# A change to a kernel

A Trainium2 kernel in raw Bass. Each change is traced through the code before it is run; then its result is given, and at the end why.

## The inputs

The reference program's inputs, by name, type and shape:

~~~text
L0_attn_x: float32 [2, 1024, 512]
L0_attn_Wq: float32 [512, 512]
L0_attn_bq: float32 [512]
L0_attn_Wk: float32 [512, 512]
L0_attn_bk: float32 [512]
L0_attn_Wv: float32 [512, 512]
L0_attn_bv: float32 [512]
L0_attn_Wo: float32 [512, 512]
L0_attn_bo: float32 [512]
L0_ffn_gate_w: float32 [1792, 512]
L0_ffn_gate_su: float32 [1792, 4]
L0_ffn_gate_sv: float32 [4, 512]
L0_ffn_up_w: float32 [1792, 512]
L0_ffn_up_su: float32 [1792, 4]
L0_ffn_up_sv: float32 [4, 512]
L0_ffn_down_w: float32 [512, 1792]
L0_ffn_down_su: float32 [512, 4]
L0_ffn_down_sv: float32 [4, 1792]
L1_attn_in_proj_w: float32 [10304, 512]
L1_attn_conv_weight: float32 [6144, 4]
L1_attn_conv_bias: float32 [6144]
L1_attn_dt_bias: float32 [64]
L1_attn_A_log: float32 [64]
L1_attn_D: float32 [64]
L1_attn_norm_weight: float32 [4096]
L1_attn_out_proj_w: float32 [512, 4096]
L1_ffn_w_gate_up: float32 [2752, 512]
L1_ffn_w_down: float32 [512, 1376]
~~~

## The kernel

This version passes the check below. Parts that the changes do not touch are left out, as marked.

~~~python
from contextlib import ExitStack
import concourse.bass as bass
from concourse import mybir
ALU = mybir.AluOpType
ACT = mybir.ActivationFunctionType
AX = mybir.AxisListType
F32 = mybir.dt.float32
F32R = mybir.dt.float32r
BF16 = mybir.dt.bfloat16
B, L, D = 2, 1024, 512
P = 128
TT = L // P
KT = D // P
HALF = 512
EPS = 1e-5
NEG = -1e30
AH, HD = 32, 16
QUAD = 4
NQ = AH // QUAD
VW = HD + 1
ROWS = 3 * HD
NF0 = 1792 // P
NF1 = (1376 + P - 1) // P
RANK = 4
MH, MP, MN, MG, MK = 64, 64, 128, 8, 4
HPG = MH // MG
GI = HPG * MP
XT = GI // P
CT = XT + 2
UNITS = 2 * MG
CPH = HALF // P
PROJ_AT = [(0, 1), (2,), (3, 4), (5,)]
SPLIT_AT = {1: (0, 1), 2: (2,), 3: (3, 4), 4: (5,)}
W_PER_G = CT + KT + XT
PROJ_PER_B = 2 * CT * MG
START = 1
ATT, PROJ, FFN0, STEPS_DT, MAMBA, FFN1, PHASES = range(7)
POST, PRE = range(2)
def build(nc, x, w_attn, qk_bias, bv, bo, w_ffn0, lr0, lr0_const, w_ffn1,
          w_mamba, w_dt, conv_par, dt_bias, a_log, d_skip, out):
    ctx = ExitStack()
    with ctx:
        def sb(name, shape, dt=F32, stack=ctx):
            return stack.enter_context(nc.sbuf_tensor(name, shape, dt))
        def sem(name):
            return ctx.enter_context(nc.semaphore(name))
        banks = ctx.enter_context(nc.psum_tensor("banks", [P, 8, HALF], F32))
        bank = [banks[:, i, :] for i in range(8)]
        X = sb("X", [P, TT, D])
        Y = sb("Y", [P, TT, D])
# ... lines 51 to 55 left out
        after = sb("after", [P, P])
# ... lines 57 to 64 left out
        shift = sb("shift", [P, 2, TT])
        with ExitStack() as s:
            xn = sb("xn", [P, 2, D], stack=s)
        with ExitStack() as s:
            V = sb("V", [P, TT, AH, VW], stack=s)
            with ExitStack() as s2:
                stack_q = [sb("stack_q0", [P, QUAD, L], F32R, stack=s2)]
                stack_k = [sb("stack_k0", [P, QUAD, L], F32R, stack=s2)]
# ... lines 73 to 84 left out
                rsum = sb("rsum", [P, CPH, QUAD], stack=s2)
                with ExitStack() as s3:
                    wv_raw = sb("wv_raw", [P, KT, D], stack=s3)
                    wv_hi = sb("wv_hi", [P, KT, D], F32R, stack=s3)
                    wv_lo = sb("wv_lo", [P, KT, D], F32R, stack=s3)
                    bv_sb = sb("bv_sb", [P, D], stack=s3)
                with ExitStack() as s3:
                    stack_q.append(sb("stack_q1", [P, QUAD, L], F32R, stack=s3))
                    stack_k.append(sb("stack_k1", [P, QUAD, L], F32R, stack=s3))
        with ExitStack() as s:
            sb("under_values", [P, TT, AH, VW], stack=s)
            wo_raw = sb("wo_raw", [P, KT, D], stack=s)
            wo_hi = sb("wo_hi", [P, KT, D], F32R, stack=s)
            wo_lo = sb("wo_lo", [P, KT, D], F32R, stack=s)
            bo_sb = sb("bo_sb", [P, D], stack=s)
        with ExitStack() as s:
            sb("under_xn_2", [P, 2, D], stack=s)
            f_raw = [sb(f"f_raw{i}", [P, 3, D], stack=s) for i in range(2)]
            f_hi = [sb(f"f_hi{i}", [P, 3, D], F32R, stack=s) for i in range(2)]
            f_lo = [sb(f"f_lo{i}", [P, 3, D], F32R, stack=s) for i in range(2)]
            f_lr = [sb(f"f_lr{i}", [RANK, 3 * P], stack=s) for i in range(2)]
            f_lrc = sb("f_lrc", [RANK, 3 * D], stack=s)
            sg = sb("sg", [P, 2, HALF], stack=s)
            hf = sb("hf", [P, 2, HALF], stack=s)
            h_hi = [sb(f"h_hi{i}", [P, L], F32R, stack=s) for i in range(2)]
            h_lo = [sb(f"h_lo{i}", [P, L], F32R, stack=s) for i in range(2)]
        with ExitStack() as s:
            EC, WE, ED, DTH, AHI, ALO = range(6)
            tab = sb("tab", [P, 6, TT, MH], stack=s)
            d_half = sb("d_half", [P, MH], stack=s)
            with ExitStack() as s2:
                m_raw = sb("m_raw", [P, 2, D], stack=s2)
                wx_hi = sb("wx_hi", [P, CT, D], F32R, stack=s2)
                wx_lo = sb("wx_lo", [P, CT, D], F32R, stack=s2)
                wg_hi = sb("wg_hi", [P, KT, D], F32R, stack=s2)
                wg_lo = sb("wg_lo", [P, KT, D], F32R, stack=s2)
                wy_hi = sb("wy_hi", [P, XT, D], F32R, stack=s2)
# ... lines 122 to 127 left out
                conv = [sb(f"conv{i}", [P, HALF], stack=s2) for i in range(2)]
                with ExitStack() as s3:
                    wdt_raw = sb("wdt_raw", [P, KT, MH], stack=s3)
                    wdt_hi = sb("wdt_hi", [P, KT, MH], F32R, stack=s3)
# ... lines 132 to 166 left out
        wv_in, wv_ready, v_used = sem("wv_in"), sem("wv_ready"), sem("v_used")
        wo_in, wo_ready, at_done, at_hi, at_free, o_done, o_free = (
            sem(n) for n in ("wo_in", "wo_ready", "at_done", "at_hi", "at_free", "o_done", "o_free"))
        wqk_in, wqk_ready, wqk_used = sem("wqk_in"), sem("wqk_ready"), sem("wqk_used")
        ring_done, ring_free = sem("ring_done"), sem("ring_free")
        part_hi_ready, part_lo_ready = sem("part_hi_ready"), sem("part_lo_ready")
        stacked = [sem("stacked0"), sem("stacked1")]
        ones_rows = sem("ones_rows")
        mx_ready, mask_built = sem("mx_ready"), sem("mask_built")
        mt_ready, mt_in = sem("mt_ready"), sem("mt_in")
        st_done = [sem("st_done0"), sem("st_done1")]
        exp_done = [sem("exp_done0"), sem("exp_done1")]
        masked = [sem("masked0"), sem("masked1")]
        pv_done, ot_ready, o_zero = sem("pv_done"), sem("ot_ready"), sem("o_zero")
        F = [{n: sem(f"{n}_{i}") for n in (
            "raw_in0", "raw_in1", "lr_const", "lr_done", "weff", "w_ready", "g_done", "u_done", "sg_done",
            "hf_done", "hi_done", "h_ready", "dn_done", "dn_used", "y_zero")}
            for i in range(2)]
        dt_turned_mm, dt_turned_ready = sem("dt_turned_mm"), sem("dt_turned_ready")
        dt_w_in, dt_w_ready, dt_mm, dt_sum, dt_soft, dt_a, dt_cs, dt_exp = (
            sem(n) for n in ("dt_w_in", "dt_w_ready", "dt_mm", "dt_sum", "dt_soft", "dt_a", "dt_cs", "dt_exp"))
        m_raw_in = [sem("m_raw_in0"), sem("m_raw_in1")]
        m_hi, m_split, cpar_in = sem("m_hi"), sem("m_split"), sem("cpar_in")
        gt_ready, m_zero = sem("gt_ready"), sem("m_zero")
        proj_done, gate_done = sem("proj_done"), sem("gate_done")
        pre_ready, conv_ready, cth_ready, xbc_ready = (
            sem(n) for n in ("pre_ready", "conv_ready", "cth_ready", "xbc_ready"))
        gate_th, gate_used = sem("gate_th"), sem("gate_used")
        xtr_done, x_tm_ready = sem("xtr_done"), sem("x_tm_ready")
        bc_done, bc_ready = sem("bc_done"), sem("bc_ready")
        au_ready, d_done, decay_ready, m_ready = (sem(n) for n in ("au_ready", "d_done", "decay_ready", "m_ready"))
# ... lines 198 to 208 left out
        def held(eng, semaphore, value):
            eng.wait_ge(semaphore, value)
            eng.sem_inc(held_waits, 1)
        def leave(eng, b, phase):
            eng.drain().then_inc(phase_end, 1)
        def enter(eng, b, phase):
            held(eng, phase_end, START + b * (5 * PHASES) + 5 * phase)
        STEPS = [(s, j) for s in range(2) for j in range(CPH * (s + 1))]
        PIECES = [(h, i, s, min((i + 1) * P - s * HALF, HALF), s == i // CPH)
                  for h in range(QUAD) for i in range(TT) for s in range(i // CPH + 1)]
        NS, NP = len(STEPS), len(PIECES)
        RING = 4 * (NQ // 2) + TT + NQ * (NP + 3)
        RING_BANKS = (4, 5, 7)
        STACKED = 16 * 6 * QUAD
        AHEAD = 6
# ... lines 224 to 258 left out
        ORDER = list(attention_order())
        def m_uses(last):
            uses = []
            for c in range(TT):
                s = c // CPH
                if not (last and s == 1):
                    uses += [("proj", s * CT + ft) for ft in PROJ_AT[c % CPH]]
                uses.append(("gate", c))
            return uses
        @block.sync
        def _(sp):
            sp.wait_ge(consts_ready, 1)
            with sp.Fori(0, B) as b:
                for h in range(2):
                    own = slice(h * CPH, (h + 1) * CPH)
                    held(sp, out_done[h], START + b * 16)
                    sp.dma_start(X[:, own, :], x[b].rearrange("(t p) d -> p t d", p=P)[:, own, :]
                                 ).then_inc(x_in[h], 16)
                enter(sp, b, ATT)
                def load_qk(f):
                    if f > 0:
                        held(sp, wqk_ready, b * 8 + 2 * f)
                        held(sp, part_lo_ready, b * 16 + 4 * f)
                    sp.dma_start(wqk_raw[:], w_attn[KT + 2 * f:KT + 2 * f + 2].rearrange("n p c -> p n c")
                                 ).then_inc(wqk_in, 16)
                    sp.dma_start(qk_b[:], qk_bias[f]).then_inc(wqk_in, 16)
                def stack(t):
# ... lines 286 to 290 left out
                    for h in range(QUAD):
                        src = slice(HD * (QUAD * par + h), HD * (QUAD * par + h + 1))
                        for dst, which, parts in ((stack_q[f % 2], 0, (part_hi, part_hi, part_lo)),
                                                  (stack_k[f % 2], 1, (part_hi, part_lo, part_hi))):
# ... lines 295 to 298 left out
                def put_maxima(t):
                    held(sp, mt_ready, b * NQ + t + 1)
                    for r, part in ((0, mt_hi), (1, mt_lo)):
                        at = 64 * (t % 2) + ROWS + r
                        sp.dma_start(stack_q[t // 2 % 2][at:at + 1, :, :].bitcast(F32),
                                     part[:].bitcast(F32)).then_inc(mt_in, 16)
                def ones_in(buf):
                    for row in (ROWS, ROWS + 1, 64 + ROWS, 64 + ROWS + 1):
                        sp.dma_start(stack_k[buf][row:row + 1, :, :].bitcast(F32), ones[0:QUAD * TT, :]
                                     ).then_inc(ones_rows, 16)
# ... lines 309 to 332 left out
                held(sp, pv_done, b * (NQ * NS) + (NQ - 2) * NS)
                sp.dma_start(wo_raw[:], w_attn[3 * KT:4 * KT].rearrange("n p c -> p n c")).then_inc(wo_in, 16)
                sp.dma_start(bo_sb[:], bo).then_inc(wo_in, 16)
                leave(sp, b, ATT)
                enter(sp, b, PROJ)
                leave(sp, b, PROJ)
                enter(sp, b, FFN0)
                def ffn_loads(i, w, n, lowrank):
                    f = F[i]
                    def load(p, par, first):
                        t = p * 2 + par
                        if not first:
                            held(sp, f["w_ready"], (b * n + t) * 3 - 3)
                        sp.dma_start(f_raw[par][:], w[t].rearrange("m p c -> p m c")).then_inc(f[f"raw_in{par}"], 16)
                        if lowrank:
                            sp.dma_start(f_lr[par][:], lr0[t]).then_inc(f[f"raw_in{par}"], 16)
                    load(0, 0, True)
                    load(0, 1, True)
                    with sp.Fori(1, n // 2) as p:
                        for par in range(2):
                            load(p, par, False)
                    if n % 2:
                        load(n // 2, 0, False)
                sp.dma_start(f_lrc[:], lr0_const).then_inc(F[0]["lr_const"], 16)
                ffn_loads(0, w_ffn0, NF0, True)
                leave(sp, b, FFN0)
                enter(sp, b, STEPS_DT)
                for dst, src in ((wdt_raw[:], w_dt), (dtb[:], dt_bias), (alog[:], a_log), (dsk[:], d_skip)):
                    sp.dma_start(dst, src).then_inc(dt_w_in, 16)
                leave(sp, b, STEPS_DT)
                def m_load(g, at, use, first=False):
                    if not first:
                        held(sp, m_split, b * (MG * W_PER_G) + use - 1)
                    sp.dma_start(m_raw[:, at % 2, :], w_mamba[g, at]).then_inc(m_raw_in[at % 2], 16)
                sp.dma_start(cpar[:], conv_par[0]).then_inc(cpar_in, 16)
                for n in range(CT):
                    m_load(0, n, n, n < 2)
                def m_group(g, last):
                    for n in range(CT, W_PER_G):
                        m_load(g, n, g * W_PER_G + n)
                    if not last:
                        for n in range(CT - 1):
                            m_load(g + 1, n, g * W_PER_G + (W_PER_G + n))
                        held(sp, conv_ready, b * PROJ_PER_B + g * (2 * CT) + 2 * CT)
                        held(sp, m_split, b * (MG * W_PER_G) + g * W_PER_G + W_PER_G)
                        sp.dma_start(cpar[:], conv_par[g + 1]).then_inc(cpar_in, 16)
                        m_load(g + 1, CT - 1, g * W_PER_G + (W_PER_G + CT - 1))
                with sp.Fori(0, MG - 1) as g:
                    m_group(g, False)
                m_group(MG - 1, True)
# ... lines 383 to 386 left out
                for h in range(2):
                    own = slice(h * CPH, (h + 1) * CPH)
                    held(sp, x_added, (b * 4 + 3) * TT + (h + 1) * CPH)
                    sp.dma_start(out[b].rearrange("(t p) d -> p t d", p=P)[:, own, :], X[:, own, :]
# ... lines 391 to 394 left out
        def _(pe):
            pe.wait_ge(consts_ready, 1)
            def three(dst, a_hi, a_lo, w_hi, w_lo, kt, first, last):
                pe.matmul(dst, a_hi(kt), w_hi(kt), start=first, stop=False)
                pe.matmul(dst, a_lo(kt), w_hi(kt), start=False, stop=False)
                return pe.matmul(dst, a_hi(kt), w_lo(kt), start=False, stop=last)
            def tokens(dst, i, w_hi, w_lo, cols=None):
                tok = slice(i * P, (i + 1) * P)
                for kt in range(KT):
                    r = three(dst, lambda k: xhi[:, k, tok], lambda k: xlo[:, k, tok],
                              lambda k: w_hi[:, k, :], lambda k: w_lo[:, k, :], kt, kt == 0, kt == KT - 1)
                return r
            def features(dst, w_hi, w_lo, s):
                tok = slice(s * HALF, (s + 1) * HALF)
                for kt in range(KT):
                    r = three(dst, lambda k: w_hi[:, k * P:(k + 1) * P], lambda k: w_lo[:, k * P:(k + 1) * P],
                              lambda k: xhi[:, k, tok], lambda k: xlo[:, k, tok], kt, kt == 0, kt == KT - 1)
                return r
            def norm_turn(e):
                for i in range(TT):
                    pe.wait_ge(xn_ready, e * TT + i + 1)
                    if i >= 2:
                        pe.wait_ge(xt_free, e * TT + i - 1)
                    for k in range(KT):
                        r = pe.transpose(bank[i % 2][:, k * P:(k + 1) * P], xn[:, i % 2, k * P:(k + 1) * P],
                                         ident[:])
                    r.then_inc(xt_done, 1)
                pe.wait_ge(xt_free, e * TT + TT)
            def ffn(b, i, n, lowrank):
                f = F[i]
                def factor(p, par, m, first=False):
                    t = p * 2 + par
                    if m == 0:
                        pe.wait_ge(f[f"raw_in{par}"], (b * ((n + 1 - par) // 2) + p) * 32 + 32)
                    dst = bank[4 + (3 * par + m) % 2]
                    if not (first and m < 2):
                        pe.wait_ge(f["weff"], (b * n + t) * 3 + m - 1)
                    if m < 2:
                        for k in range(KT):
                            r = pe.matmul(dst[:, k * P:(k + 1) * P],
                                          f_lrc[:, m * D + k * P:m * D + (k + 1) * P],
                                          f_lr[par][:, m * P:(m + 1) * P], start=True, stop=True,
                                          skip_group_check=True)
                    else:
                        r = pe.matmul(dst[:], f_lr[par][:, 2 * P:3 * P], f_lrc[:, 2 * D:3 * D],
                                      start=True, stop=True)
                    r.then_inc(f["lr_done"], 1)
                def gate(t, par, s, first=False):
                    if s == 0:
                        pe.wait_ge(f["w_ready"], (b * n + t) * 3 + 1)
                    if not first:
                        pe.wait_ge(f["hf_done"], (b * n + t) * 2 + s - 1)
                    features(bank[2 * s][:], f_hi[par][:, 0, :], f_lo[par][:, 0, :], s).then_inc(f["g_done"], 1)
                def up(t, par, s):
                    if s == 0:
                        pe.wait_ge(f["w_ready"], (b * n + t) * 3 + 2)
                    features(bank[2 * s + 1][:], f_hi[par][:, 1, :], f_lo[par][:, 1, :], s).then_inc(f["u_done"], 1)
                def down(t, par, i, first=False):
                    if i == 0:
                        pe.wait_ge(f["w_ready"], (b * n + t) * 3 + 3)
                    if i % CPH == 0:
                        pe.wait_ge(f["h_ready"], (b * n + t) * 2 + (i // CPH + 1))
                    for i in (i, i + 1):
                        if not (first and i < 2):
                            pe.wait_ge(f["dn_used"], (b * n + t) * TT + i - 1)
                        tok = slice(i * P, (i + 1) * P)
                        three(bank[6 + i % 2][:], lambda k: h_hi[par][:, tok], lambda k: h_lo[par][:, tok],
                              lambda k: f_hi[par][:, 2, :], lambda k: f_lo[par][:, 2, :], 0, True, True
                              ).then_inc(f["dn_done"], 1)
                def step(p, par, more2, more1, first=False):
                    t = p * 2 + par
                    for q in range(4):
                        if more2 and lowrank and q < 3:
                            factor(p + 1, par, q)
                        if more1:
                            (gate if q % 2 == 0 else up)(t + 1, 1 - par, q // 2)
                        down(t, par, 2 * q, first)
                if lowrank:
                    pe.wait_ge(f["lr_const"], b * 16 + 16)
                    for par in range(2):
                        for m in range(3):
                            factor(0, par, m, par == 0)
                for s in range(2):
                    gate(0, 0, s, True)
                    up(0, 0, s)
                step(0, 0, True, True, True)
                step(0, 1, True, True)
                with pe.Fori(1, (n - 2) // 2) as p:
                    for par in range(2):
                        step(p, par, True, True)
                for t in range((n - 2) // 2 * 2, n):
                    step(t // 2, t % 2, t + 2 < n, t + 1 < n)
            with pe.Fori(0, B) as b:
                norm_turn(b * 4)
                enter(pe, b, ATT)
# ... lines 490 to 598 left out
                for s in range(2):
                    tok = slice(s * HALF, (s + 1) * HALF)
                    for kt in range(KT):
                        r = three(bank[5 + s][0:MH, :], lambda k: wdt_hi[:, k, :], lambda k: wdt_lo[:, k, :],
# ... lines 603 to 609 left out
                def decay_sums():
                    pe.wait_ge(dt_a, b + 1)
                    for k, m in enumerate((upto, after, ones)):
                        pe.matmul(bank[5 + k][:], m[:], a_all[:].rearrange("p c h -> p (c h)"), start=True, stop=True
                                  ).then_inc(dt_cs, 1)
                def project(g, s, ft):
                    pe.wait_ge(m_split, b * (MG * W_PER_G) + g * W_PER_G + (ft + 1))
                    features(bank[ft % 2][:], wx_hi[:, ft, :], wx_lo[:, ft, :], s).then_inc(proj_done, 1)
                def bank_read(g, at, uses):
                    if at < 2:
                        pe.wait_ge(conv_ready, b * PROJ_PER_B + CT + g * (2 * CT))
                        pe.wait_ge(gate_used, START + (b * MG + g) * TT)
                        return
                    kind, n = uses[at - 2]
                    if kind == "proj":
                        pe.wait_ge(conv_ready, b * PROJ_PER_B + CT + g * (2 * CT) + (n + 1))
                    else:
                        pe.wait_ge(gate_used, START + (b * MG + g) * TT + (n + 1))
                def turn_out(it):
                    pe.wait_ge(yn_ready, START + it + 1)
                    for k in range(XT):
                        r = pe.transpose(bank[2][:, k * P:(k + 1) * P], yn[:, k * P:(k + 1) * P], ident[:])
                    r.then_inc(yt_done, 1)
                def project_out(it):
                    pe.wait_ge(yt_ready, START + it + 1)
                    for k in range(XT):
                        r = three(bank[3][:], lambda q: yt_hi[:, q, :], lambda q: yt_lo[:, q, :],
                                  lambda q: wy_hi[:, q, :], lambda q: wy_lo[:, q, :], k, k == 0, k == XT - 1)
                    r.then_inc(mo_done, 1)
                def decays(it):
                    pe.wait_ge(au_ready, it + 1)
                    pe.wait_ge(decay_ready, START + it)
                    for q in range(2):
                        h4 = slice(q * HPG // 2, (q + 1) * HPG // 2)
                        dst = bank[4 + q][:].rearrange("p (h l) -> p h l", l=P)
                        pe.matmul(dst, after_r[:], au_hi[:, h4, :], start=True, stop=False)
                        r = pe.matmul(dst, after_r[:], au_lo[:, h4, :], start=False, stop=True)
                    r.then_inc(d_done, 1)
# ... lines 648 to 736 left out
        def _(act):
            act.wait_ge(consts_ready, 1)
            def turned(src):
                return src.rearrange("p (k t) -> p k t", t=P)
            def normed_y(e):
                for i in range(TT):
                    if i % CPH == 0:
                        act.wait_ge(rstd_ready[POST], e * 2 + i // CPH + 1)
                    act.activation(Y[:, i, :], Y[:, i, :], ACT.Identity, scale=rstd[:, POST, i:i + 1],
                                   bias=shift[:, POST, i:i + 1]).then_inc(y_normed, 1)
            def normed_x(e):
                for i in range(TT + 1):
                    if i < TT:
                        if i % CPH == 0:
                            act.wait_ge(rstd_ready[PRE], e * 2 + i // CPH + 1)
                        if i >= 2:
                            act.wait_ge(xt_done, e * TT + i - 1)
                        act.activation(xn[:, i % 2, :], X[:, i, :], ACT.Identity, scale=rstd[:, PRE, i:i + 1],
                                       bias=shift[:, PRE, i:i + 1]).then_inc(xn_ready, 1)
                    if i > 0:
                        act.wait_ge(xt_done, e * TT + i)
                        act.copy(xhi[:, :, (i - 1) * P:i * P], turned(bank[(i - 1) % 2])).then_inc(xt_hi, 1)
            def ffn(b, i, n):
                f = F[i]
                def hidden(p, par, first=False):
                    for s in range(2):
                        it = (b * n + p * 2 + par) * 2 + s
                        act.wait_ge(f["g_done"], it + 1)
                        act.activation(sg[:, s, :], bank[2 * s], ACT.Silu).then_inc(f["sg_done"], 1)
                        act.wait_ge(f["hf_done"], it + 1)
                        if not first:
                            act.wait_ge(f["dn_done"], (b * n + p * 2 + par) * TT - TT)
                        act.copy(h_hi[par][:, s * HALF:(s + 1) * HALF], hf[:, s, :]).then_inc(f["hi_done"], 1)
                hidden(0, 0, True)
                hidden(0, 1, True)
                with act.Fori(1, n // 2) as p:
                    for par in range(2):
                        hidden(p, par)
                if n % 2:
                    hidden(n // 2, 0)
            with act.Fori(0, B) as b:
# ... lines 778 to 819 left out
                def split_hi(dst, n, g):
                    act.wait_ge(m_raw_in[n % 2], (b * (MG * W_PER_G // 2) + g * (W_PER_G // 2) + n // 2) * 16 + 16)
                    raw = m_raw[:, n % 2, :]
                    if n >= CT + KT:
                        col = CT * (MK + 1) + (n - CT - KT)
                        act.activation(raw, raw, ACT.Copy, scale=cpar[:, col:col + 1])
                        act.drain()
                    act.copy(dst, raw).then_inc(m_hi, 1)
                held(act, cpar_in, (b * MG + 1) * 16)
                for n in range(2):
# ... lines 830 to 845 left out
                def before_conv(src, pi, n, s, first=False):
                    ft, par = n % CT, n % 2
                    act.wait_ge(proj_done, pi + 1)
                    if not first:
                        act.wait_ge(xbc_ready, pi - 1)
                    if not s:
                        act.copy(carry[:, ft, :], src[:, HALF - MK + 1:HALF])
                    o = ft * (MK + 1)
                    act.activation(conv[par][:], src, ACT.Identity, scale=cpar[:, o + MK - 1:o + MK],
                                   bias=cpar[:, o + MK:o + MK + 1]).then_inc(pre_ready, 1)
                def conv_tanh(pi, n, s):
                    act.wait_ge(conv_ready, pi + 1)
                    act.activation(xbc[s][:, n % CT, :], conv[n % 2][:], ACT.Tanh, scale=0.5).then_inc(cth_ready, 1)
                def turned_hi(it):
                    act.wait_ge(yt_done, it + 1)
                    act.wait_ge(mo_done, START + it)
                    act.copy(yt_hi[:], turned(bank[2])).then_inc(yt_hi_ready, 1)
                def decay_exp(it):
                    act.wait_ge(d_done, START + it + 1)
                    act.wait_ge(intra_done, START + it)
                    act.activation(decay[:].rearrange("p (a h) l -> p a (h l)", a=2), banks[:, 4:6, :], ACT.Exp
                                   ).then_inc(decay_ready, 1)
# ... lines 868 to 871 left out
                    def more_splits(c):
                        if c == 0:
                            for k in range(2, KT):
                                split_hi(wg_hi[:, k, :], CT + k, g)
                        if c == 1:
                            for k in range(2, XT):
                                split_hi(wy_hi[:, k, :], CT + KT + k, g)
# ... lines 879 to 955 left out
        def _(dve):
# ... lines 957 to 975 left out
            def norm_lo(e):
                for i in range(TT):
                    dve.wait_ge(xt_hi, e * TT + i + 1)
                    dve.tensor_tensor(xlo[:, :, i * P:(i + 1) * P], bank[i % 2].rearrange("p (k t) -> p k t", t=P),
                                      xhi[:, :, i * P:(i + 1) * P].bitcast(F32), ALU.subtract).then_inc(xt_free, 1)
            def ffn(b, i, n, lowrank):
                f = F[i]
                def scale(p, par, m):
                    it = (b * n + p * 2 + par) * 3 + m
                    dve.wait_ge(f["lr_done"], it + 1)
                    dve.tensor_tensor(f_raw[par][:, m, :], f_raw[par][:, m, :], bank[4 + (3 * par + m) % 2],
                                      ALU.mult).then_inc(f["weff"], 1)
                def hidden(t, par, s):
                    it = (b * n + t) * 2 + s
                    dve.drain()
                    dve.wait_ge(f["sg_done"], it + 1)
                    dve.wait_ge(f["u_done"], it + 1)
                    dve.tensor_tensor(hf[:, s, :], sg[:, s, :], bank[2 * s + 1], ALU.mult).then_inc(f["hf_done"], 1)
                def hidden_lo(t, par, s):
                    dve.wait_ge(f["hi_done"], (b * n + t) * 2 + s + 1)
                    cols = slice(s * HALF, (s + 1) * HALF)
                    dve.tensor_tensor(h_lo[par][:, cols], hf[:, s, :], h_hi[par][:, cols].bitcast(F32),
                                      ALU.subtract).then_inc(f["h_ready"], 1)
                def gather(t, i):
                    for i in (i, i + 1):
                        dve.wait_ge(f["dn_done"], (b * n + t) * TT + (i + 1))
                        dve.tensor_tensor(Y[:, i, :], bank[6 + i % 2], Y[:, i, :], ALU.add).then_inc(f["dn_used"], 1)
                def step(p, par, more2, more1):
                    t = p * 2 + par
                    for q in range(4):
                        if more2 and lowrank and q < 3:
                            scale(p + 1, par, q)
                        if more1 and q % 2:
                            hidden(t + 1, 1 - par, q // 2)
                        gather(t, 2 * q)
                        if more1 and q % 2:
                            hidden_lo(t + 1, 1 - par, q // 2)
                if lowrank:
                    for par in range(2):
                        for m in range(3):
                            scale(0, par, m)
                for s in range(2):
                    hidden(0, 0, s)
                    dve.drain()
                    hidden_lo(0, 0, s)
                held(dve, f["y_zero"], b + 1)
                with dve.Fori(0, (n - 2) // 2) as p:
                    for par in range(2):
                        step(p, par, True, True)
                for t in range((n - 2) // 2 * 2, n):
                    step(t // 2, t % 2, t + 2 < n, t + 1 < n)
            with dve.Fori(0, B) as b:
# ... lines 1028 to 1034 left out
                for what, *arg in ORDER:
                    if what == "proj":
# ... lines 1037 to 1039 left out
                        dve.scalar_tensor_tensor(out=part_lo[:, which, cols], in0=bank[RING_BANKS[ring % 3]],
                                                 scalar=qk_b[:, which:which + 1],
                                                 in1=part_hi[:, which, cols].bitcast(F32),
                                                 op0=ALU.add, op1=ALU.subtract).then_inc(part_lo_ready, 1)
                        dve.drain().then_inc(ring_free, 1)
                        ring += 1
# ... lines 1046 to 1105 left out
                for i in range(TT + 1):
                    if i < TT:
                        dve.wait_ge(at_hi, b * TT + i + 1)
                        tok = slice(i * P, (i + 1) * P)
                        dve.tensor_tensor(xlo[:, :, tok], bank[2 + i % 2].rearrange("p (k t) -> p k t", t=P),
                                          xhi[:, :, tok].bitcast(F32), ALU.subtract).then_inc(at_free, 1)
                    if i > 0:
                        dve.wait_ge(o_done, b * TT + i)
# ... lines 1114 to 1125 left out
                def by_token(par_tile):
                    return par_tile[:].unsqueeze(1).broadcast_to([P, TT, MH])
# ... lines 1128 to 1140 left out
                dve.drain()
                dve.tensor_tensor(a_all[:], dt_sp[:], by_token(neg_a), ALU.mult).then_inc(dt_a, 1)
                dve.tensor_scalar(tab[:, DTH, :, :], dt_sp[:], 0.5, None, ALU.mult)
                dve.drain()
# ... lines 1145 to 1168 left out
                def twice_silu(pi, n, s):
                    dve.wait_ge(cth_ready, pi + 1)
                    dve.scalar_tensor_tensor(out=xbc[s][:, n % CT, :], in0=xbc[s][:, n % CT, :], scalar=1.0,
                                             in1=conv[n % 2][:], op0=ALU.add, op1=ALU.mult).then_inc(xbc_ready, 1)
                def masked(it):
                    cb = bank[3][:, P:2 * P]
                    dve.wait_ge(bc_ready, START + it + 1)
                    dve.tensor_tensor(cb, cb, quarter[:], ALU.mult)
                    dve.drain()
                    dve.wait_ge(decay_ready, START + it + 1)
                    dve.tensor_tensor(decay[:], decay[:], cb.unsqueeze(1).broadcast_to([P, HPG, P]), ALU.mult
                                      ).then_inc(m_ready, 1)
                def turned_lo(it):
                    dve.wait_ge(yt_hi_ready, it + 1)
                    dve.tensor_tensor(yt_lo[:], bank[2].rearrange("p (k t) -> p k t", t=P), yt_hi[:].bitcast(F32),
                                      ALU.subtract).then_inc(yt_ready, 1)
                def gather(it, c):
                    dve.wait_ge(mo_done, START + it + 1)
                    dve.tensor_tensor(Y[:, c, :], bank[3], Y[:, c, :], ALU.add).then_inc(mo_used, 1)
                def by_head(t):
                    return t.rearrange("p (h d) -> p h d", d=MP)
                def tables(g, s):
                    heads = bass.ds(g * HPG, HPG)
                    for kind in range(6):
                        dve.tensor_copy(gt[:, kind, s * CPH:(s + 1) * CPH, :],
                                        tab[:, kind, s * CPH:(s + 1) * CPH, heads])
                    dve.tensor_copy(gd[:, s, :], d_half[:, heads]).then_inc(gt_ready, 1)
                def m_group(g, first, last):
# ... lines 1197 to 1202 left out
                    for c in range(TT):
# ... lines 1204 to 1225 left out
                        dve.scalar_tensor_tensor(out=g_th[:], in0=g_th[:], scalar=1.0, in1=bank[at % 2],
                                                 op0=ALU.add, op1=ALU.mult).then_inc(gate_used, 1)
                        at += 1
                        dve.wait_ge(inter_used, START + it + 1)
# ... lines 1230 to 1245 left out
                        dve.scalar_tensor_tensor(out=yn[:], in0=yv[:], scalar=rg[:], in1=g_th[:],
                                                 op0=ALU.mult, op1=ALU.mult).then_inc(yn_ready, 1)
                tables(0, 0)
                for n in range(CT):
# ... lines 1250 to 1256 left out
                m_group(0, True, False)
                with dve.Fori(1, MG - 1) as g:
                    m_group(g, False, False)
                m_group(MG - 1, False, True)
# ... lines 1261 to 1271 left out
        def _(pool):
# ... lines 1273 to 1277 left out
            def select(m, src, op, p_step, x_step, fill):
                pool.affine_select(out=m[:], in_=src[:], compare_op=op, fill=fill, base=0,
                                   pattern=[[x_step, P]], channel_multiplier=p_step)
# ... lines 1281 to 1288 left out
            pool.drain().then_inc(consts_ready, 1)
            def split(hi, lo, raw):
                pool.tensor_scalar(hi, raw, 1.0, 1.0, ALU.mult, ALU.mult)
                pool.drain()
                return pool.tensor_tensor(lo, raw, hi.bitcast(F32), ALU.subtract)
            def root(kind, e, h):
                own = slice(h * CPH, (h + 1) * CPH)
                pool.wait_ge(var_ready[kind], e * 2 + h + 1)
                pool.tensor_tensor(rstd[:, kind, own], var_eps[:, kind, own], half_neg[:, 0:CPH], ALU.pow)
                pool.drain()
                pool.tensor_tensor(shift[:, kind, own], neg_mean[:, kind, own], rstd[:, kind, own], ALU.mult
                                   ).then_inc(rstd_ready[kind], 1)
            def add_normed(e, e_next):
                root(POST, e, 0)
                root(POST, e, 1)
                for i in range(TT):
                    pool.wait_ge(y_normed, e * TT + i + 1)
                    pool.tensor_tensor(X[:, i, :], X[:, i, :], Y[:, i, :], ALU.add).then_inc(x_added, 1)
                    if e_next is not None and i == CPH + 1:
                        root(PRE, e_next, 0)
                if e_next is not None:
                    root(PRE, e_next, 1)
                pool.drain()
            def ffn(b, i, n, lowrank):
                f = F[i]
                pool.memset(Y[:], 0.0).then_inc(f["y_zero"], 1)
                def split_tile(p, par, first=False):
                    t = b * n + p * 2 + par
                    for m in range(3):
                        if lowrank:
                            held(pool, f["weff"], t * 3 + (m + 1))
                        elif m == 0:
                            held(pool, f[f"raw_in{par}"], (b * ((n + 1 - par) // 2) + p) * 16 + 16)
                        if not first:
                            if m == 0:
                                held(pool, f["u_done"], t * 2 - 2)
                            if m == 2:
                                held(pool, f["dn_done"], t * TT - TT)
                        split(f_hi[par][:, m, :], f_lo[par][:, m, :], f_raw[par][:, m, :]).then_inc(f["w_ready"], 1)
                split_tile(0, 0, True)
                split_tile(0, 1, True)
                with pool.Fori(1, n // 2) as p:
                    for par in range(2):
                        split_tile(p, par)
                if n % 2:
                    split_tile(n // 2, 0)
            with pool.Fori(0, B) as b:
                root(PRE, b * 4, 0)
                root(PRE, b * 4, 1)
                enter(pool, b, ATT)
                pool.memset(mask_qk[:], 0.0)
                pool.drain()
                pool.affine_select(out=mask_qk[:, HALF - P:HALF], in_=mask_qk[:, HALF - P:HALF],
                                   compare_op=ALU.is_ge, fill=NEG, base=0, pattern=[[-1, P]],
                                   channel_multiplier=1).then_inc(mask_built, 1)
                ring = 0
                for what, *arg in ORDER:
                    if what == "proj":
                        f, use = arg
                        ring += 1
# ... lines 1349 to 1389 left out
                def split_lo(hi, lo, n, g):
                    pool.wait_ge(m_hi, b * (MG * W_PER_G) + g * W_PER_G + (n + 1))
                    pool.tensor_tensor(lo, m_raw[:, n % 2, :], hi.bitcast(F32), ALU.subtract).then_inc(m_split, 1)
                def decay_terms(c, it):
                    held(pool, d_done, START + it)
                    for dst, kind in ((au_hi, AHI), (au_lo, ALO)):
                        r = pool.affine_select(out=dst[:], in_=gt[:, kind, c, :].unsqueeze(2).broadcast_to([P, HPG, P]),
                                               compare_op=ALU.is_ge, fill=0.0, base=0, pattern=[[0, HPG], [1, P]],
                                               channel_multiplier=-1)
                    r.then_inc(au_ready, 1)
                def by_head(t):
                    return t.rearrange("p (h d) -> p h d", d=MP)
                def per_head(t):
                    return t.unsqueeze(2).broadcast_to([P, HPG, MP])
                def m_group(g, first, last):
                    sm = (b * MG + g) * (TT - 1)
                    for c in range(TT):
                        it = (b * MG + g) * TT + c
                        pool.wait_ge(x_tm_ready, START + it + 1)
                        pool.wait_ge(intra_done, START + it)
                        pool.tensor_tensor(by_head(xdt[:]), by_head(x_tm[:]), per_head(gt[:, DTH, c, :]), ALU.mult)
                        if c < TT - 1:
                            pool.wait_ge(st_mm, START + sm + c)
                            pool.tensor_tensor(by_head(xw[:]), by_head(x_tm[:]), per_head(gt[:, WE, c, :]), ALU.mult)
                        pool.wait_ge(y_ready, START + it)
                        pool.tensor_tensor(by_head(xd[:]), by_head(x_tm[:]), per_head(gd[:, c // CPH, :]), ALU.mult
                                           ).then_inc(pool_x, 1)
                        if c == 1:
# ... lines 1418 to 1422 left out
                        if c < TT - 1:
                            pool.wait_ge(state_ready, it + 1)
                            pool.wait_ge(inter_done, START + it + 1)
                            pool.tensor_tensor(by_head(state[:]), by_head(state[:]), per_head(gt[:, ED, c, :]),
                                               ALU.mult).then_inc(state_dec, 1)
                            if c == CPH - 1:
                                held(pool, gt_ready, (b * MG + g) * 2 + 2)
# ... lines 1430 to 1433 left out
                        held(pool, ss_ready, START + it + 1)
                        pool.tensor_scalar(rg[:], ss[:], 4.0 / GI, 4 * EPS, ALU.mult, ALU.add)
                        pool.drain()
                        pool.tensor_tensor(rg[:], rg[:], half_neg[:, 0:1], ALU.pow).then_inc(rg_ready, 1)
# ... lines 1438 to 1453 left out
                m_group(0, True, False)
                with pool.Fori(1, MG - 1) as g:
                    m_group(g, False, False)
                m_group(MG - 1, False, True)
# ... lines 1458 to 1463 left out
def kernel(**inputs):
    import numpy as np
    import concourse.bacc as bacc
    from concourse.bass_utils import run_bass_kernel_spmd as run
    a = {k: np.asarray(v) for k, v in inputs.items()}
    def by_out(w):
        n = w.shape[0] // P
        return w.reshape(n, P, KT, P).transpose(0, 3, 2, 1).reshape(n, P, KT * P)
    def by_in(w):
        return w.T.reshape(-1, P, w.shape[0])
    def rows(w, n):
        return np.pad(w, ((0, n - w.shape[0]), (0, 0)))
    def everywhere(v):
        return np.broadcast_to(v[None, :], (P, v.shape[0]))
# ... lines 1478 to 1497 left out
    def channels(v):
        rest = v.shape[1:]
        return np.concatenate([v[:inner].reshape(MG, XT, P, *rest), v[inner:inner + gn].reshape(MG, 1, P, *rest),
                               v[inner + gn:].reshape(MG, 1, P, *rest)], 1)
# ... lines 1502 to 1515 left out
    for name, v in arrays.items():
        v = np.ascontiguousarray(v)
        feed[f"in_{name}"] = v
        args[name] = nc.dram_tensor(f"in_{name}", v.shape, mybir.dt.from_np(v.dtype), kind="ExternalInput").ap()
    args["out"] = nc.dram_tensor("out_y", (B, L, D), F32, kind="ExternalOutput").ap()
# ... lines 1521 to 1524 left out
~~~

## The check

Each version is built for the chip and then run in the instruction-level simulator with its race detector on. The run must end, and the outputs must be finite and agree with the reference within bounds. A version can fail by a data race, a semaphore race, a deadlock, NaN or inf, wrong values, a read of memory that it has not written, or a refusal by the build. The simulator fills memory that was never written with NaN and refuses most reads of bytes that still belong to an earlier tile.

## Change 1, to the kernel above

~~~diff
--- before.py
+++ after.py
@@ -22,6 +22,8 @@
 NF0 = 1792 // P
 NF1 = (1376 + P - 1) // P
 RANK = 4
+STACK_AT = (0, 32, 64)
+STACK = STACK_AT[-1] + RANK
 MH, MP, MN, MG, MK = 64, 64, 128, 8, 4
 HPG = MH // MG
 GI = HPG * MP
@@ -102,8 +104,10 @@
             f_raw = [sb(f"f_raw{i}", [P, 3, D], stack=s) for i in range(2)]
             f_hi = [sb(f"f_hi{i}", [P, 3, D], F32R, stack=s) for i in range(2)]
             f_lo = [sb(f"f_lo{i}", [P, 3, D], F32R, stack=s) for i in range(2)]
-            f_lr = [sb(f"f_lr{i}", [RANK, 3 * P], stack=s) for i in range(2)]
-            f_lrc = sb("f_lrc", [RANK, 3 * D], stack=s)
+            lr_raw = [sb(f"lr_raw{i}", [STACK, 3 * P], stack=s) for i in range(2)]
+            lrc_raw = sb("lrc_raw", [STACK, 3 * D], stack=s)
+            f_lr = [sb(f"f_lr{i}", [STACK, 3 * P], F32R, stack=s) for i in range(2)]
+            f_lrc = sb("f_lrc", [STACK, 3 * D], F32R, stack=s)
             sg = sb("sg", [P, 2, HALF], stack=s)
             hf = sb("hf", [P, 2, HALF], stack=s)
             h_hi = [sb(f"h_hi{i}", [P, L], F32R, stack=s) for i in range(2)]
@@ -179,7 +183,7 @@
         masked = [sem("masked0"), sem("masked1")]
         pv_done, ot_ready, o_zero = sem("pv_done"), sem("ot_ready"), sem("o_zero")
         F = [{n: sem(f"{n}_{i}") for n in (
-            "raw_in0", "raw_in1", "lr_const", "lr_done", "weff", "w_ready", "g_done", "u_done", "sg_done",
+            "raw_in0", "raw_in1", "lr_const", "lr_zero", "lr_ready", "lr_done", "weff", "w_ready", "g_done", "u_done", "sg_done",
             "hf_done", "hi_done", "h_ready", "dn_done", "dn_used", "y_zero")}
             for i in range(2)]
         dt_turned_mm, dt_turned_ready = sem("dt_turned_mm"), sem("dt_turned_ready")
@@ -345,7 +349,8 @@
                             held(sp, f["w_ready"], (b * n + t) * 3 - 3)
                         sp.dma_start(f_raw[par][:], w[t].rearrange("m p c -> p m c")).then_inc(f[f"raw_in{par}"], 16)
                         if lowrank:
-                            sp.dma_start(f_lr[par][:], lr0[t]).then_inc(f[f"raw_in{par}"], 16)
+                            for at in STACK_AT:
+                                sp.dma_start(lr_raw[par][at:at + RANK, :], lr0[t]).then_inc(f[f"raw_in{par}"], 16)
                     load(0, 0, True)
                     load(0, 1, True)
                     with sp.Fori(1, n // 2) as p:
@@ -353,7 +358,9 @@
                             load(p, par, False)
                     if n % 2:
                         load(n // 2, 0, False)
-                sp.dma_start(f_lrc[:], lr0_const).then_inc(F[0]["lr_const"], 16)
+                held(sp, F[0]["lr_zero"], b + 1)
+                for at in STACK_AT:
+                    sp.dma_start(lrc_raw[at:at + RANK, :], lr0_const).then_inc(F[0]["lr_const"], 16)
                 ffn_loads(0, w_ffn0, NF0, True)
                 leave(sp, b, FFN0)
                 enter(sp, b, STEPS_DT)
@@ -425,7 +432,7 @@
                 def factor(p, par, m, first=False):
                     t = p * 2 + par
                     if m == 0:
-                        pe.wait_ge(f[f"raw_in{par}"], (b * ((n + 1 - par) // 2) + p) * 32 + 32)
+                        pe.wait_ge(f["lr_ready"], b * n + t + 1)
                     dst = bank[4 + (3 * par + m) % 2]
                     if not (first and m < 2):
                         pe.wait_ge(f["weff"], (b * n + t) * 3 + m - 1)
@@ -470,7 +477,6 @@
                             (gate if q % 2 == 0 else up)(t + 1, 1 - par, q // 2)
                         down(t, par, 2 * q, first)
                 if lowrank:
-                    pe.wait_ge(f["lr_const"], b * 16 + 16)
                     for par in range(2):
                         for m in range(3):
                             factor(0, par, m, par == 0)
@@ -1311,7 +1317,19 @@
                 pool.drain()
             def ffn(b, i, n, lowrank):
                 f = F[i]
+                if lowrank:
+                    for raw in (lrc_raw, *lr_raw):
+                        pool.memset(raw[:], 0.0)
+                    pool.drain().then_inc(f["lr_zero"], 1)
                 pool.memset(Y[:], 0.0).then_inc(f["y_zero"], 1)
+                def factor_tile(p, par):
+                    held(pool, f[f"raw_in{par}"], (b * ((n + 1 - par) // 2) + p) * 64 + 64)
+                    pool.tensor_scalar(f_lr[par][:], lr_raw[par][:], 1.0, 1.0, ALU.mult, ALU.mult)
+                    pool.drain()
+                    low = slice(STACK_AT[1], STACK_AT[1] + RANK)
+                    pool.tensor_tensor(f_lr[par][low, :], lr_raw[par][low, :], f_lr[par][low, :].bitcast(F32),
+                                       ALU.subtract).then_inc(f["lr_ready"], 1)
+                    pool.drain()
                 def split_tile(p, par, first=False):
                     t = b * n + p * 2 + par
                     for m in range(3):
@@ -1325,11 +1343,26 @@
                             if m == 2:
                                 held(pool, f["dn_done"], t * TT - TT)
                         split(f_hi[par][:, m, :], f_lo[par][:, m, :], f_raw[par][:, m, :]).then_inc(f["w_ready"], 1)
-                split_tile(0, 0, True)
-                split_tile(0, 1, True)
-                with pool.Fori(1, n // 2) as p:
+                if lowrank:
+                    held(pool, f["lr_const"], b * 48 + 48)
+                    pool.tensor_scalar(f_lrc[:], lrc_raw[:], 1.0, 1.0, ALU.mult, ALU.mult)
+                    pool.drain()
+                    low = slice(STACK_AT[2], STACK_AT[2] + RANK)
+                    pool.tensor_tensor(f_lrc[low, :], lrc_raw[low, :], f_lrc[low, :].bitcast(F32), ALU.subtract)
+                    pool.drain()
+                    for par in range(2):
+                        factor_tile(0, par)
+                for par in range(2):
+                    split_tile(0, par, True)
+                    if lowrank:
+                        factor_tile(1, par)
+                with pool.Fori(1, n // 2 - 1) as p:
                     for par in range(2):
                         split_tile(p, par)
+                        if lowrank:
+                            factor_tile(p + 1, par)
+                for par in range(2):
+                    split_tile(n // 2 - 1, par)
                 if n % 2:
                     split_tile(n // 2, 0)
             with pool.Fori(0, B) as b:
~~~

### Trace

1. The hunks, in order.
- Constants: `STACK_AT = (0, 32, 64)`, `STACK = 68`.
- SBUF: new F32 `lr_raw[0..1]` [68, 384] and `lrc_raw` [68, 1536]; `f_lr` and `f_lrc` become F32R with 68 partitions.
- Semaphores: `lr_zero` and `lr_ready` in both `F[i]`.
- SP `load`: three DMAs of `lr0[t]` into `lr_raw[par]`, each +16 on `raw_in{par}`.
- SP: waits `lr_zero >= b + 1`, then three DMAs into `lrc_raw` on `lr_const`.
- PE `factor`: waits on `lr_ready` instead of `raw_in{par}`.
- PE: the `lr_const` wait is removed.
- Pool: memsets of the raw tiles, `lr_zero`, new `factor_tile`.
- Pool: the split of `f_lrc`, and a rearranged `split_tile` loop.

2. Arithmetic. After `factor_tile`, `f_lr` holds hi in rows 0-3, lo in rows 32-35 and hi in rows 64-67. `f_lrc` holds hi, hi, lo, since its `low` uses `STACK_AT[2]`. The contraction over 68 partitions gives hi·hi + lo·hi + hi·lo, the same three terms as `three`. The remaining rows are zero in both operands: the raw tiles are memset, and `tensor_scalar` copies all 68 rows.

3. First writes. The Pool `ffn` memsets `lrc_raw` and both `lr_raw`, then `pool.drain().then_inc(f["lr_zero"], 1)`. SP holds on `lr_zero >= b + 1` before the `lrc_raw` DMAs and before `ffn_loads`, so every DMA follows the memsets. The call of the Pool `ffn` and the `enter` before it are left out. `f_lr[par][:]` and `f_lrc[:]` are written whole under their own names before any matmul reads them.

4. Counts on `raw_in`. NF0 = 14, so each parity has (14 + 1 − par) // 2 = 7 loads. A low-rank load is now 4 DMAs, 64 increments. `factor_tile(p, par)` waits for (7b + p)·64 + 64: 64 at b = 0, p = 0; 256 at p = 3; 448 at p = 6; 512 at b = 1, p = 0.
Can a later load's increments fill an earlier wait? Load t waits `w_ready >= (b*n + t)*3 - 3`, the finished split of tile t − 2. Pool issues that split after the `raw_in` wait of tile t − 2, so each wait meets a full total.

5. The removed `lr_const` wait. Pool now waits `b * 48 + 48` for 3 DMAs of 16, writes `f_lrc` and drains before `factor_tile(0, 0)`. PE's first `factor` waits `lr_ready >= 14b + 1`, which that `factor_tile` raises. The dependency moves through Pool intact.

6. `lr_ready` order. Pool runs `factor_tile` for t = 0, 1, then t = 2, 3 in the `for par` block, then p + 1 = 2..6 in `Fori(1, 6)`, giving t = 4..13. That is 14 increments per b in order of t, against PE's `b * n + t + 1`. Splits cover t = 0, 1, then 2..11, then `n // 2 - 1` = 6 gives t = 12, 13. For FFN1, n = 11: splits t = 0, 1, then `Fori(1, 4)` gives 2..7, then p = 4 gives 8, 9, and `n % 2` gives 10. All tiles are covered once.

7. Does DVE's `scale` still see `f_raw` loaded? It waits `lr_done`, from a matmul that waited `lr_ready`, from a Pool instruction behind the `raw_in` wait that includes the `f_raw` DMA. The chain is unbroken.

8. Overwrites. `factor_tile(t+2)` rewrites `f_lr[par]`, read by the factor matmuls of tile t. It follows `split_tile(t)`, whose m = 2 step held `weff >= t*3 + 3`; that scale waited for the `lr_done` of the last matmul of tile t. The DMA of tile t + 2 rewrites `lr_raw[par]`, read by `factor_tile(t)`. That tile ends in `pool.drain()` and precedes `split_tile(t)`, whose `w_ready` releases the DMA. Neither overwrite can overtake its reader.

9. Deadlock, first trips (b = 0). Pool order: FT0, FT1, S0, FT2, S1, FT3, S2, FT4, and so on. PE order: factor(0), factor(1), gate(0), up(0), then step t issues factor(t+2), gate/up(t+1), down(t).
- S0 needs `weff` 1..3. PE factor(0) needs FT0 and, at m = 2, `weff >= 1`; DVE supplies these in its opening `scale` loop.
- FT2 needs load 2, which waits `w_ready >= 3`, met by S0. SP issues loads 0 and 1 without a wait.
- S1 needs `weff` 4..6 from factor(1), which needs only FT1.
- Step 0: factor(2, m=0) needs `lr_ready >= 3` (FT2); gate(1) needs `w_ready >= 4` from S1, next on Pool and free of step 0.

10. Deadlock, middle and last trips. S6 needs `weff` 19..21 (factor(6), step 4), `u_done >= 10` (up(4), step 3) and `dn_done >= 40` (down(4), end of step 4). Step 4 needs FT6 and S5, both before S6 on Pool. FT8 follows S6 and needs load 8, released by `w_ready >= 21` from S6. SP reaches load 8 after load 7, released by S5. Step 6 then needs FT8 and S7, and S7 needs step 5, which needs FT7 and S6. At the end, step 11 needs FT13, issued after S11, with load 13 released by `w_ready >= 36`. S12 and S13 follow. No cycle appears.

11. Operand legality. The Pool operands are all SBUF. The DMAs on SP go F32 to F32 raw tiles, which avoids a cast; the Trainium skill (DMA: Bandwidth & Descriptors) states that a float32r destination always casts and that only GpSimd's queue can cast. The `tensor_scalar` into F32R and the `bitcast(F32)` subtract have the form of `split`. The low slices start at partitions 32 and 64, with output and both inputs on the same partitions, and a drain separates each dependent pair. The matmuls have K = 68 from partition 0, both operands F32R, 128 output partitions and N = 128 or 512, within one bank. The Trainium skill does not say whether a 68-row F32R operand has a further limit, so this stays a small open risk.

12. Space and semaphores. Per partition the FFN scope grows by 2·1536 + 6144 = 9216 bytes. The printed FFN tiles total about 83 KiB: 4 `under_xn_2`, 36 weights, 18 factors, 8 `sg`/`hf`, 16 `h`. The attention scope holds `V` at 17 KiB and four 16 KiB stacks, 81 KiB before its left-out tiles. The full total cannot be formed. Four semaphores are added to a printed count near 100.

13. Weighing. No fault was found that is certain on any schedule. The riskiest new access is `factor_tile` rewriting `f_lr[par]` while PE may read it, closed by `held(pool, f["weff"], t * 3 + (m + 1))` at m = 2 in the preceding `split_tile`. Residual risks are a build refusal over the 68-row F32R operands or space, and a race involving the opening memsets against earlier users of those bytes in left-out lines. The version is expected to pass.

Verdict before the run: it passes the check (chance of passing: 80 in 100).

### Result

The version passed the check. It also gave the right result on a Trainium2 chip.

## Why change 1 passed

A near version failed with a data race:

~~~text
RaceCondition: Serialization hazard (Pool instruction with Q7 core 0 reading SBUF partitions 32-47 then Pool instruction with Q7 core 2 reading SBUF partitions 32-47): the earlier instruction is Pool instruction #185 and engine Pool is only synchronized with Pool instructions through #184 when the current instruction issues; two Q7 cores both reading, or both writing, the same 16 SBUF partitions at the same time can corrupt data and hang the Pool engine (seen on trn2 hardware). Make the Pool engine wait for the earlier instruction's completion before it issues the current one.
Earlier instruction:
[cut]
~~~

From that version to this one:

~~~diff
--- before.py
+++ after.py
@@ -1330,4 +1330,5 @@
                     pool.tensor_tensor(f_lr[par][low, :], lr_raw[par][low, :], f_lr[par][low, :].bitcast(F32),
                                        ALU.subtract).then_inc(f["lr_ready"], 1)
+                    pool.drain()
                 def split_tile(p, par, first=False):
                     t = b * n + p * 2 + par
~~~

The fragile place is the end of `factor_tile`. Its subtract covers only `low`, partitions 32-35, and its `lr_ready` increment is awaited by PE, not by Pool. The next Pool engine instruction starts at partition 0. After `factor_tile(0, 0)` it is the `tensor_scalar` of `factor_tile(0, 1)` over 68 partitions; later it is the one in `split` over 128. The `held` between them waits on other semaphores.

The deciding rule comes from the message: two Q7 cores must not both read, or both write, the same 16 partitions at once. Core 0 on partitions 32-47 (#185) is likely the subtract. Core 2 is likely that next `tensor_scalar`, and #184 the one already drained. The closing `pool.drain()` supplies the wait that the message asks for. The `f_lrc` subtract at partition 64 is followed by a drain too.

The Trainium skill ("GPSIMD Engine Reference") agrees that consecutive Pool instructions are no barrier between cores.

The version with the drain was right on the chip; the near version on a chip is not run.

The trace in hindsight. The real risk was missed. Step 13 ranked the `f_lr[par]` overwrite highest. Step 8 credited the closing `pool.drain()` only with protecting `lr_raw`, and step 11 checked drains between dependent pairs only. Steps 4 to 10 carried the forecast.

Step 9, "needs only FT1": `factor(0, 1, m)` also waits `weff` >= 2, 3, 4. Step 12, "about 83 KiB": 4 + 36 + 18 + 8 + 16 = 82.

Step 3 rested on the left-out call of the Pool `ffn`, step 12 on left-out tiles. The build and the chip run settle the 68-row F32R operands and the space. The race detector reported nothing against the opening memsets.

To carry over. When a change adds a Pool instruction on a partition slice that starts above partition 0, check that a drain or a completion wait on Pool separates it from both neighbouring Pool instructions that touch those partitions, even where they share no tensor.
